# A change to a kernel

A Trainium2 kernel in raw Bass. Each change is traced through the code before it is run; then its result is given, and at the end why.

## The inputs

From the reference program:

~~~python
kernel_name = 'mk_gnn_preln_d4_gnn_r32_9e9c52'
~~~

The reference program's inputs, by name, type and shape:

~~~text
x: float32 [3125, 32]
src: int32 [103125]
dst: int32 [103125]
edge_attr_2: float32 [103125, 2]
edge_attr_3: float32 [103125, 3]
L0_gnn_w: float32 [4, 32, 32]
L0_gnn_fc_w: float32 [1, 64]
L0_gnn_fc_b: float32 [1]
L0_gnn_bias: float32 [32]
L1_gnn_W1_l: float32 [32, 64]
L1_gnn_b1: float32 [64]
L1_gnn_W1_r: float32 [32, 64]
L1_gnn_W2_l: float32 [64, 32]
L1_gnn_b2: float32 [32]
L1_gnn_W2_r: float32 [64, 32]
L2_gnn_g: float32 [32, 96]
L2_gnn_mu: float32 [3, 2]
L2_gnn_sigma: float32 [3, 2]
L2_gnn_root: float32 [32, 32]
L2_gnn_bias: float32 [32]
L3_gnn_stn1_w: float32 [125, 1, 64]
L3_gnn_stn1_b: float32 [64]
L3_gnn_stn2_w: float32 [125, 64, 64]
L3_gnn_stn2_b: float32 [64]
L3_gnn_stn3_w: float32 [64, 64]
L3_gnn_stn3_b: float32 [64]
L3_gnn_stn4_w: float32 [64, 3]
L3_gnn_stn4_b: float32 [3]
L3_gnn_conv_w: float32 [125, 32, 32]
L3_gnn_conv_b: float32 [32]
~~~

## The kernel

This version passes the check below. Parts that the changes do not touch are left out, as marked.

~~~python
from contextlib import ExitStack
import concourse.bass as bass
from concourse import mybir
F32 = mybir.dt.float32
I32 = mybir.dt.int32
BF16 = mybir.dt.bfloat16
ALU = mybir.AluOpType
ACT = mybir.ActivationFunctionType
AX = mybir.AxisListType
P = 128
N = 3125
E = 103125
NB = -(-N // P)
NP = NB * P
NH = NB + 1
HB = 13
STEPS = E // (HB * P) + 1
EP = STEPS * HB * P
# ... lines 19 to 21 left out
TB = 32
QUARTERS = 4
F = 32
FAR = F + 5 + 64
# ... lines 26 to 29 left out
        self.blocks = 2 * pairs
# ... lines 31 to 39 left out
class Chain:
    def __init__(self, eng, sem):
        self.eng, self.sem, self.n = eng, sem, 0
    def step(self, ins):
        ins.then_inc(self.sem, 1)
        self.n += 1
        self.eng.wait_ge(self.sem, self.n)
    def restart(self):
        self.eng.sem_clear(self.sem)
        self.n = 0
def new_sem(nc, c, name):
    handle = nc.alloc_semaphore(name)
    c.callback(nc.release_semaphore, handle)
    c.callback(nc.gpsimd.sem_clear, handle)
    return handle
def rows_sem(nc, name):
    return nc.alloc_semaphore(name)
def stage_setup(nc, g, ins):
    R, D = g.R, g.D
    with ExitStack() as c:
        sb = lambda name, shape, dt: c.enter_context(nc.sbuf_tensor(name, shape, dt))
        sem = lambda name: new_sem(nc, c, name)
        iota_i = sb("su_iota_i", [P, P], I32)
# ... lines 63 to 76 left out
        steps = sem("su_steps")
        with nc.Block() as block:
            @block.gpsimd
            def _(pool):
                nc.gpsimd.iota(iota_i[:], [[1, P]], base=0, channel_multiplier=0).then_inc(iotas, 1)
                nc.gpsimd.iota(pidx_i[:], [[0, 1]], base=0, channel_multiplier=1).then_inc(iotas, 1)
                nc.gpsimd.iota(node_i[:], [[P, NH]], base=0, channel_multiplier=1).then_inc(iotas, 1)
                nc.gpsimd.memset(zeros[:], 0.0).then_inc(fills, 1)
                nc.gpsimd.memset(pad_key[:], PAD_KEY).then_inc(fills, 1)
            @block.vector
            def _(dve):
# ... lines 88 to 91 left out
                nc.vector.memset(g.ones[:], 1.0)
                nc.vector.memset(g.zero_bf[:], 0.0)
# ... lines 94 to 99 stand in the diff
                    nc.vector.tensor_scalar(pg_i[:, k:k + 1], pidx_i[:], o.shift, None, ALU.logical_shift_right)
                ch.step(nc.vector.tensor_scalar(cg_i[:], iota_i[:], R.shift, None, ALU.logical_shift_right))
# ... lines 102 to 110 left out
            def _(sp):
# ... lines 112 to 116 left out
                for name in ("src", "dst"):
                    sp.dma_start(g.pad[name][E:EP].rearrange("(p f) -> p f", p=1), pad_key[:]).then_inc(copied, 16)
                for name, width in (("edge_attr_3", 3), ("edge_attr_2", 2)):
                    sp.dma_start(g.pad[name][E * width:EP * width].rearrange("(p f) -> p f", p=1),
                                 zeros[0:1, 0:(EP - E) * width]).then_inc(copied, 16)
                for o, fill in ((R, fill_r), (D, fill_d)):
# ... lines 123 to 128 stand in the diff
        sb = lambda name, shape, dt: c.enter_context(nc.sbuf_tensor(name, shape, dt))
# ... lines 130 to 139 stand in the diff
            def _(sp):
                for k in keys:
                    sp.dma_start(g.key_i[k][:].rearrange("p (s j) -> p s j", j=HB),
                                 g.pad[k].rearrange("(s p j) -> p s j", p=P, j=HB)).then_inc(loaded, 16)
# ... lines 144 to 150 stand in the diff
                dve.wait_ge(loaded, 64)
                for k in keys:
                    ch.step(nc.vector.tensor_copy(g.key_f[k][:], g.key_i[k][:]))
                    ch.step(nc.vector.tensor_scalar(lo_i[:], g.key_i[k][:], P - 1, None, ALU.bitwise_and))
# ... lines 155 to 167 stand in the diff
                    for slot in range(4):
                        dve.wait_ge(counted, i * 4 + (slot - 3))
# ... lines 170 to 174 left out
            def _(pe):
                for cnt in count:
                    nc.tensor.matmul(cnt[:], g.zero_bf[:], g.zero_bf[:, 0:NH], start=True, stop=False)
                with pe.Fori(0, STEPS // 2) as i:
# ... lines 179 to 185 stand in the diff
                    nc.tensor.matmul(cnt[:], g.zero_bf[:], g.zero_bf[:, 0:NH],
                                     start=False, stop=True).then_inc(counted, 1)
def stage_starts(nc, g):
    with ExitStack() as c:
        sb = lambda name, shape, dt: c.enter_context(nc.sbuf_tensor(name, shape, dt))
        sem = lambda name: new_sem(nc, c, name)
# ... lines 192 to 201 left out
        steps, needed, summed = sem("st_steps"), sem("st_needed"), sem("st_summed")
        ready, scattered = sem("st_ready"), rows_sem(nc, "st_scattered")
        with nc.Block() as block:
# ... lines 205 to 240 left out
            def _(pe):
                for n, o in enumerate(g.orders):
                    pe.wait_ge(needed, n + 1)
                    nc.tensor.matmul(ps_in[:], g.below[:], need[:], start=True, stop=True)
                    nc.tensor.matmul(ps_tot[:], g.ones[:], need[:], start=True, stop=True).then_inc(summed, 1)
            @block.gpsimd
            def _(pool):
                for n, o in enumerate(g.orders):
                    pool.wait_ge(ready, n + 1)
                    for b in range(NB):
                        pool.indirect_dma_start(
                            out=o.first[:, :], out_offset=bass.IndirectOffsetOnAxis(ap=mark[n][:, b:b + 1], axis=0),
# ... lines 253 to 259 stand in the diff
        sb = lambda name, shape, dt: c.enter_context(nc.sbuf_tensor(f"so_{o.name}_{name}", shape, dt))
        ps = lambda name, shape: c.enter_context(nc.psum_tensor(f"so_{o.name}_{name}", shape, F32))
# ... lines 262 to 271 stand in the diff
        pick = sb("pick", [P, HB, NH], F32)
        slot = sb("slot", [P, HB], F32)
# ... lines 274 to 278 left out
        ps_hist = [ps(f"hist{i}", [P, HB, NH]) for i in two]
        ps_look = [ps(f"look{i}", [P, HB, NH]) for i in two]
# ... lines 281 to 301 stand in the diff
            def _(dve):
                ch = Chain(dve, steps)
# ... lines 304 to 316 stand in the diff
                                                              g.before[:], ALU.is_equal, ALU.mult, accum_out=rank[b][:, j:j + 1])
                    last.then_inc(row_used, 1)
# ... lines 319 to 325 left out
                        ch.step(ins)
                    dve.sem_inc(tables, 1)
# ... lines 328 to 334 stand in the diff
                    ch.step(nc.vector.tensor_copy(slot_i[:], slot[:]))
                    ch.step(nc.vector.tensor_scalar(part_i[:], slot_i[:], P - 1, None, ALU.bitwise_and))
# ... lines 337 to 339 left out
                    if not first:
                        dve.wait_ge(scattered[b], turn * (16 * HB))
                    nc.vector.scalar_tensor_tensor(place[b][:], part[:], float(o.tiles), slot[:], ALU.mult, ALU.add)
# ... lines 343 to 385 stand in the diff
                with pool.Fori(0, half) as i:
                    for b in two:
                        pool.wait_ge(placed, i * 2 + (b + 1))
                        pool.sem_inc(taken, 1)
# ... lines 390 to 394 left out
                for b in two:
                    pool.wait_ge(scattered[b], half * 16 * HB)
def stage_chunks(nc, g):
    with ExitStack() as c:
        sb = lambda name, shape, dt=F32: c.enter_context(nc.sbuf_tensor(name, shape, dt))
        sem = lambda name: new_sem(nc, c, name)
        first = {o.name: sb(f"ck_first_{o.name}", [P, o.chunks // P]) for o in g.orders}
# ... lines 402 to 406 left out
        loaded, steps, made, stored = sem("ck_loaded"), sem("ck_steps"), sem("ck_made"), sem("ck_stored")
# ... lines 408 to 431 left out
def stage_spread(nc, g, name, table, width, to):
    per = g.R.chunks // P
    with ExitStack() as c:
        rows = c.enter_context(nc.sbuf_tensor(f"{name}_rows", [P, per, width], F32))
# ... lines 436 to 438 left out
            def _(pool):
                for j in range(per):
                    pool.indirect_dma_start(out=rows[:, j, :], out_offset=None, in_=table[:, :],
                                            in_offset=bass.IndirectOffsetOnAxis(ap=g.chunk_row[:, j:j + 1], axis=0)).then_inc(got, 16)
            @block.sync
            def _(sp):
                sp.wait_ge(got, 16 * per)
                sp.dma_start(to.rearrange("(p f) w -> p (f w)", p=P), rows[:].rearrange("p f w -> p (f w)")).then_inc(stored, 16)
                sp.wait_ge(stored, 16)
# ... lines 448 to 452 left out
            def _(pool):
                for b in range(NB):
                    pool.indirect_dma_start(out=to[:, b, :], out_offset=None, in_=sums[:, :],
                                            in_offset=bass.IndirectOffsetOnAxis(ap=o.last[:, b:b + 1], axis=0)).then_inc(got, 16)
                pool.wait_ge(got, 16 * NB)
def stage_collect_quarters(nc, g, name, sums, to):
    o = g.D
    last_row = (o.chunks // QUARTERS - 1) * QUARTERS
    with ExitStack() as c:
# ... lines 462 to 464 left out
        loaded, steps = new_sem(nc, c, f"{name}_loaded"), new_sem(nc, c, f"{name}_steps")
# ... lines 466 to 468 left out
            def _(pool):
                for b in range(NB):
                    pool.indirect_dma_start(out=to[:, b, :], out_offset=None, in_=sums[:, :],
                                            in_offset=bass.IndirectOffsetOnAxis(ap=o.last[:, b:b + 1], axis=0)).then_inc(got, 16)
            @block.sync
            def _(sp):
                sp.dma_start(ends[:].rearrange("p q f -> p (q f)"), sums[last_row:last_row + QUARTERS - 1, :]
                             .rearrange("q f -> (q f)").unsqueeze(0).to_broadcast([P, (QUARTERS - 1) * F])).then_inc(loaded, 16)
# ... lines 477 to 488 left out
    per = o.tiles // QUARTERS
    with ExitStack() as c:
        sb = lambda nm, shape, dt=F32: c.enter_context(nc.sbuf_tensor(f"ga_{nm}", shape, dt))
        sem = lambda nm: new_sem(nc, c, f"ga_{nm}")
        rec = sb("rec", [P, o.tiles, o.words], I32)
        mu, scale, diff = sb("mu", [P, 3, 2]), sb("scale", [P, 3, 2]), sb("diff", [P, per, 3, 2])
        loaded, steps, dists, done = sem("loaded"), sem("steps"), sem("dists"), sem("done")
# ... lines 496 to 498 left out
            def _(sp):
                sp.dma_start(rec[:].rearrange("p t w -> p (t w)"), o.rec.rearrange("(p t) w -> p (t w)", p=P)).then_inc(loaded, 16)
                for to, view in ((mu, mu_in), (scale, sigma_in)):
                    sp.dma_start(to[:].rearrange("p k d -> p (k d)"),
                                 view.rearrange("k d -> (k d)").unsqueeze(0).to_broadcast([P, 6])).then_inc(loaded, 16)
                sp.wait_ge(loaded, 48)
# ... lines 505 to 519 left out
            def _(act):
                act.wait_ge(dists, 1)
                flat = gauss[:].rearrange("p t q k -> p (t q k)")
                nc.scalar.activation(flat, flat, ACT.Exp, scale=-0.5).then_inc(done, 1)
                act.wait_ge(done, 1)
def stage_dense(nc, g, name, src, k, weights, width, dst, weight_parts):
    G5 = 5
    with ExitStack() as c:
        sb = lambda nm, shape, dt=F32: c.enter_context(nc.sbuf_tensor(f"{name}_{nm}", shape, dt))
        sem = lambda nm: new_sem(nc, c, f"{name}_{nm}")
        rows = sb("rows", [P, G5, k])
        cols = sb("cols", [k, G5, P])
        ps_t = [c.enter_context(nc.psum_tensor(f"{name}_ps_t{i}", [k, 4, P], F32)) for i in range(2)]
        ps_o = c.enter_context(nc.psum_tensor(f"{name}_ps_o", [P, G5, width], F32))
        loaded, staged, turned, copied, done, taken, seen = (
            sem(n) for n in ("loaded", "staged", "turned", "copied", "done", "taken", "seen"))
        with nc.Block() as block:
            @block.sync
            def _(sp):
                for to, view in weight_parts:
                    sp.dma_start(to, view).then_inc(loaded, 16)
                if weight_parts:
                    sp.wait_ge(loaded, 16 * len(weight_parts))
            @block.vector
            def _(dve):
                with dve.Fori(0, NB // G5) as i:
                    nc.vector.tensor_copy(rows[:], src[:, bass.ds(i * G5, G5), 0:k]).then_inc(staged, 1)
                    dve.wait_ge(done, i + 1)
                    nc.vector.tensor_copy(dst[:, bass.ds(i * G5, G5), :], ps_o[:]).then_inc(taken, 1)
                    dve.wait_ge(taken, i + 1)
# ... lines 550 to 564 left out
            def _(act):
                with act.Fori(0, NB // G5) as i:
                    act.wait_ge(turned, i + 1)
                    nc.scalar.copy(cols[:, 0:4, :], ps_t[0][:])
                    nc.scalar.copy(cols[:, 4:5, :], ps_t[1][:, 0:1, :]).then_inc(copied, 1)
# ... lines 570 to 584 left out
        sb = lambda nm, shape: c.enter_context(nc.sbuf_tensor(f"{name}_{nm}", shape, F32))
# ... lines 586 to 591 left out
        sb = lambda name, shape, dt=F32: c.enter_context(nc.sbuf_tensor(name, shape, dt))
        sem = lambda name: new_sem(nc, c, name)
# ... lines 594 to 596 left out
        loaded, steps, zeroed = sem("a0_loaded"), sem("a0_steps"), sem("a0_zeroed")
# ... lines 598 to 600 left out
            def _(pool):
                nc.gpsimd.memset(g.x[:], 0.0).then_inc(zeroed, 1)
# ... lines 603 to 611 left out
            def _(dve):
                ch = Chain(dve, steps)
                dve.wait_ge(loaded, 64)
                for half in range(2):
                    ch.step(nc.vector.tensor_mul(prod[:], w[:], fc[:, half * F:(half + 1) * F].unsqueeze(1).to_broadcast([F, 4, F])))
                    ch.step(nc.vector.tensor_reduce(g.att_w[:, half * 4:half * 4 + 4], prod[:], AX.X, ALU.add))
def stage_attention_tables(nc, g, ins):
    with ExitStack() as c:
        sb = lambda name, shape, dt=F32: c.enter_context(nc.sbuf_tensor(name, shape, dt))
        sem = lambda name: new_sem(nc, c, name)
        row = sb("a1_row", [P, NB, FAR])
# ... lines 623 to 625 left out
        loaded, steps, made, stored = sem("a1_loaded"), sem("a1_steps"), sem("a1_made"), sem("a1_stored")
        with nc.Block() as block:
            @block.sync
            def _(sp):
                sp.dma_start(fc_b[:], ins["L0_gnn_fc_b"].rearrange("(a b) -> a b", a=1).to_broadcast([P, 1])).then_inc(loaded, 16)
                sp.wait_ge(made, 1)
                sp.dma_start(node_rows(g.att_table), row[:]).then_inc(stored, 16)
                sp.dma_start(node_rows(g.near_table), near[:]).then_inc(stored, 16)
                sp.wait_ge(stored, 32)
# ... lines 635 to 646 left out
    C8, S = o.per_tile, o.chunk
    with ExitStack() as c:
        sb = lambda name, shape, dt=F32: c.enter_context(nc.sbuf_tensor(f"at_{name}", shape, dt))
        ps = lambda name, shape: c.enter_context(nc.psum_tensor(f"at_{name}", shape, F32))
        sem = lambda name: new_sem(nc, c, f"at_{name}")
        two = range(2)
# ... lines 653 to 661 left out
        spread = sb("spread", [P, TB, 4, C8])
        sums = [sb(f"sums{b}", [F + 1, 4, TB, C8]) for b in two]
# ... lines 664 to 669 left out
        steps, taken, terms = sem("steps"), sem("taken"), sem("terms")
        turned, shifts, probs, turned_back, spreads, summed, copied = (
            sem(n) for n in ("turned", "shifts", "probs", "turned_back", "spreads", "summed", "copied"))
# ... lines 673 to 677 left out
                def load(n, b):
                    sp.dma_start(rec[b][:], rec_v[:, bass.ds(n * TB, TB), :]).then_inc(rec_in[b], 16)
                    for h in range(4):
                        sp.dma_start(near[b][h * TB:(h + 1) * TB, :], near_v[h, bass.ds(n * TB, TB), :],
                                     allow_slow_non_contiguous=True).then_inc(near_in[b], 16)
# ... lines 683 to 782 left out
        sb = lambda name, shape, dt=F32: c.enter_context(nc.sbuf_tensor(f"af_{name}", shape, dt))
        sem = lambda name: new_sem(nc, c, f"af_{name}")
        top, keep, upto = sb("top", [4, V]), sb("keep", [4, V]), sb("upto", [4, V])
        decay = sb("decay", [4, V])
        loaded, steps, differences, exps, made, stored = (sem(n) for n in ("loaded", "steps", "differences", "exps", "made", "stored"))
# ... lines 788 to 810 left out
            def _(act):
                act.wait_ge(differences, 1)
                nc.scalar.activation(top[:], top[:], ACT.Exp).then_inc(exps, 1)
                act.wait_ge(differences, 2)
                nc.scalar.activation(decay[:], decay[:], ACT.Exp).then_inc(exps, 1)
def stage_attention_join(nc, g):
# ... lines 817 to 819 left out
    with ExitStack() as c:
        sb = lambda name, shape, dt=F32: c.enter_context(nc.sbuf_tensor(f"aj_{name}", shape, dt))
        sem = lambda name: new_sem(nc, c, f"aj_{name}")
        two = range(2)
# ... lines 824 to 826 left out
        run = [sb(f"run{b}", [F + 1, 4, V]) for b in two]
        rows = [sb(f"rows{b}", [P, parts, W]) for b in two]
        ps_rows = c.enter_context(nc.psum_tensor("aj_ps_rows", [P, parts, 256], F32))
        loaded, out = [sem(f"loaded{b}") for b in two], [sem(f"out{b}") for b in two]
        steps, scanned, turned, copied, seen = (sem(n) for n in ("steps", "scanned", "turned", "copied", "seen"))
# ... lines 832 to 834 left out
                def load(n, b):
                    sp.dma_start(raw[b][:].rearrange("f h v -> f (h v)"),
                                 g.att_raw[:, bass.ds(n * (4 * V), 4 * V)]).then_inc(loaded[b], 16)
                    for src, to in ((g.factor, factor), (g.decay, decay)):
                        sp.dma_start(to[b][:], src[:, bass.ds(n * V, V)].unsqueeze(0).to_broadcast([F + 1, 4, V])).then_inc(loaded[b], 16)
# ... lines 840 to 893 left out
        steps = new_sem(nc, c, "am_steps")
# ... lines 895 to 903 left out
class Spline:
    K = 125
    def __init__(self, nc, c, g, name, fin, fout, sums, stored=None, near=None):
        o = g.R
        self.nc, self.g, self.o, self.fin, self.fout, self.sums = nc, g, o, fin, fout, sums
# ... lines 909 to 916 left out
        sb = lambda nm, shape, dt=F32: c.enter_context(nc.sbuf_tensor(f"{name}_{nm}", shape, dt))
        ps = lambda nm, shape: c.enter_context(nc.psum_tensor(f"{name}_{nm}", shape, F32))
        sem = lambda nm: new_sem(nc, c, f"{name}_{nm}")
# ... lines 920 to 926 left out
        self.up, self.down = sb("up", [P, TB * 3, 5]), sb("down", [P, TB * 3, 5])
        self.pair = sb("pair", [P, TB, 25])
        self.basis = [sb(f"basis{k}", [P, self.HT, K]) for k in range(2)]
        self.lows, self.highs, self.floor, self.roof = (sb(n, [P, 5]) for n in ("lows", "highs", "floor", "roof"))
        self.spread_to = [sb(f"spread{k}", [P, self.XT, fin, C8]) for k in range(2)]
        self.outer = sb("outer", [K, fin, V])
        self.run, self.carry = sb("run", [fout, V]), sb("carry", [fout, 1])
# ... lines 934 to 943 left out
        self.loaded = [sem(f"loaded{b}") for b in range(self.bufs)]
        self.loads = 16 * (1 + (stored is not None) + (near is not None))
        self.const, self.keep_in, self.out = sem("const"), sem("keep_in"), sem("out")
        self.shifts, self.positions, self.bases, self.spreads = sem("shifts"), sem("positions"), sem("bases"), sem("spreads")
# ... lines 948 to 951 left out
    def begin_sync(self, sp, weights):
        sp.dma_start(self.w[:], weights).then_inc(self.const, 16)
    def load(self, sp, m, b):
        sp.dma_start(self.rec[b][:], self.rec_v[:, bass.ds(m * TB, TB), :]).then_inc(self.loaded[b], 16)
        if self.stored is not None:
            sp.dma_start(self.far[b][:], self.stored[:, bass.ds(m * TB, TB), :]).then_inc(self.loaded[b], 16)
        if self.near is not None:
            sp.dma_start(self.shift[b][:], self.near[bass.ds(m * self.V, self.V), :].rearrange("(t c) d -> c t d", c=self.C8)).then_inc(self.loaded[b], 16)
# ... lines 960 to 962 left out
        for k, (lo, hi) in enumerate(((ends, 0.0), (-ends, 0.0), (0.0, 0.0), (0.0, -ends), (0.0, ends))):
# ... lines 964 to 988 left out
        up, down = self.up, self.down
# ... lines 990 to 1005 left out
    def spread(self, dve, m, b, steps):
# ... lines 1007 to 1013 left out
    def scan(self, dve, ch, m):
# ... lines 1015 to 1021 left out
    def begin_tensor(self, pe):
        pe.wait_ge(self.const, 16)
        pe.sem_inc(self.products, 1)
        pe.sem_inc(self.made, 1)
        pe.sem_inc(self.turned, 1)
# ... lines 1027 to 1031 left out
    def outer_products(self, pe, m):
        ring = len(self.ps_outer)
        for t in range(TB):
# ... lines 1035 to 1038 left out
            if self.fin == 1:
                if t == 0:
                    pe.wait_ge(self.outers, m + 1)
                to = self.ps_outer[0][:, 0, t * self.C8:(t + 1) * self.C8]
            else:
                if t >= ring:
                    pe.wait_ge(self.outers, m * TB + (t - ring + 2))
                to = self.ps_outer[t % ring][:].rearrange("k f c -> k (f c)")
# ... lines 1047 to 1049 left out
    def through_weights(self, pe, m):
        pe.wait_ge(self.outers, m + 2 if self.fin == 1 else m * TB + (TB + 1))
        pe.wait_ge(self.scanned, m + 1)
        for f in range(self.fin):
            last = self.nc.tensor.matmul(self.ps_out[:], self.w[:, f, :], self.outer[:, f, :], start=(f == 0), stop=(f == self.fin - 1))
        last.then_inc(self.made, 1)
    def turn(self, pe, m):
        pe.wait_ge(self.scanned, m + 2)
        pe.wait_ge(self.copied, m + 1)
        pe.sem_inc(self.seen, 1)
        for q in range(self.parts):
            last = self.nc.tensor.transpose(self.ps_rows[:, q, :], self.run[:, q * P:(q + 1) * P], self.g.ident[0:self.fout, 0:self.fout])
        last.then_inc(self.turned, 1)
    def load_marks(self, act, m):
        act.dma_start(self.keep[:], self.keep_v[:, bass.ds(m * self.V, self.V)].to_broadcast([self.fout, self.V])).then_inc(self.keep_in, 16)
    def begin_scalar(self, act):
        self.load_marks(act, 0)
        act.sem_inc(self.outers, 1)
        act.sem_inc(self.copied, 1)
        act.sem_inc(self.out, 16)
    def copy_products(self, act, m):
# ... lines 1071 to 1078 left out
    def store_rows(self, act, m):
        act.wait_ge(self.turned, m + 2)
        act.wait_ge(self.out, m * 16 + 16)
        self.nc.scalar.copy(self.rows[:], self.ps_rows[:]).then_inc(self.copied, 1)
        act.wait_ge(self.copied, m + 2)
        act.dma_start(self.sums[bass.ds(m * self.V, self.V), :].rearrange("(q p) w -> p q w", p=P), self.rows[:]).then_inc(self.out, 16)
        self.load_marks(act, m + 1)
# ... lines 1086 to 1131 stand in the diff
        steps, taken = new_sem(nc, c, f"{name}_steps"), new_sem(nc, c, f"{name}_taken")
        o, two = g.R, range(2)
        with nc.Block() as block:
            @block.sync
            def _(sp):
# ... lines 1137 to 1139 left out
                with sp.Fori(1, o.pairs) as i:
                    for b in two:
                        sp.wait_ge(sl.spreads, i * (2 * sl.XS) + ((b - 1) * sl.XS + 1))
                        sl.load(sp, i * 2 + b, b)
            @block.gpsimd
            def _(pool):
                with pool.Fori(0, o.pairs) as i:
                    for b in two:
                        pool.wait_ge(sl.loaded[b], i * sl.loads + sl.loads)
                        pool.sem_inc(taken, 1)
# ... lines 1150 to 1153 left out
            def _(dve):
                ch = Chain(dve, steps)
                first, rest = range(2), range(2, sl.XS)
# ... lines 1157 to 1191 left out
            def _(act):
                sl.begin_scalar(act)
                with act.Fori(0, o.blocks) as n:
                    sl.copy_products(act, n)
                    sl.store_rows(act, n)
                sl.end_scalar(act)
def stage_aggregate(nc, g, name, table, sums, gauss=None, sl=None, sl_from=0, sl_count=0, sl_weights=None):
    o = g.D
    Q = QUARTERS
# ... lines 1201 to 1204 left out
    per = o.tiles // Q
    with ExitStack() as c:
        sb = lambda nm, shape, dt=F32: c.enter_context(nc.sbuf_tensor(f"{name}_{nm}", shape, dt))
        ps = lambda nm, shape: c.enter_context(nc.psum_tensor(f"{name}_{nm}", shape, F32))
        sem = lambda nm: new_sem(nc, c, f"{name}_{nm}")
        two = range(2)
# ... lines 1211 to 1214 left out
        run = [sb(f"run{b}", [Q * F, V]) for b in two]
# ... lines 1216 to 1218 left out
        loaded, out = ([sem(f"{n}{b}") for b in two] for n in ("loaded", "out"))
        gathered = [rows_sem(nc, f"{name}_gathered{b}") for b in two]
        steps, taken, seen = sem("steps"), sem("taken"), sem("seen")
# ... lines 1222 to 1227 left out
                def load(n, b):
                    sp.dma_start(rec[b][:].rearrange("p q t w -> p q (t w)"),
                                 rec_v[:, :, bass.ds(n * GT, GT), :].rearrange("p q t w -> p q (t w)")).then_inc(loaded[b], 16)
                    for q in range(Q):
                        marks = o.keep[bass.ds(n * V + q * (o.chunks // Q), V)]
                        sp.dma_start(keep[b][q * F:(q + 1) * F, :], marks.rearrange("(a v) -> a v", a=1).to_broadcast([F, V])).then_inc(loaded[b], 16)
# ... lines 1234 to 1370 left out
def stage_nodes(nc, g, name, biases, work, stores=()):
    with ExitStack() as c:
        sb = lambda nm, shape: c.enter_context(nc.sbuf_tensor(f"{name}_{nm}", shape, F32))
        sem = lambda nm: new_sem(nc, c, f"{name}_{nm}")
        rows = [sb(f"bias{k}", [P, view.shape[0]]) for k, view in enumerate(biases)]
        t = NormBuffers(nc, c, name)
        loaded, steps, finished, stored, act_in, act_out = (
            sem(n) for n in ("loaded", "steps", "finished", "stored", "act_in", "act_out"))
        calls = []
        with nc.Block() as block:
# ... lines 1381 to 1390 left out
            def _(dve):
# ... lines 1392 to 1394 left out
                def act_in_place(ap, func):
                    calls.append((ap, func))
                    dve.sem_inc(act_in, 1)
                    dve.wait_ge(act_out, len(calls))
                work(ch, rows, act_in_place, t)
                dve.sem_inc(finished, 1)
            @block.scalar
            def _(act):
                for k, (ap, func) in enumerate(calls):
                    act.wait_ge(act_in, k + 1)
                    nc.scalar.activation(ap, ap, func).then_inc(act_out, 1)
def layers(nc, g, ins, out):
    bc = lambda ap, width: ap.unsqueeze(1).to_broadcast([P, NB, width])
    per_node = lambda ap, width: ap.unsqueeze(2).to_broadcast([P, NB, width])
    def elu(ch, act, to, tmp):
        ch.step(nc.vector.tensor_scalar(tmp, to, 0.0, None, ALU.min))
        act(tmp, ACT.Exp)
        ch.step(nc.vector.tensor_scalar(tmp, tmp, -1.0, None, ALU.add))
        ch.step(nc.vector.scalar_tensor_tensor(to, to, 0.0, tmp, ALU.max, ALU.add))
# ... lines 1414 to 1427 stand in the diff
            elu(ch, act, g.spline_h[:], tmp[:])
            ch.step(nc.vector.tensor_mul(g.spline_h[:], g.spline_h[:], per_node(g.valid[:], 64)))
# ... lines 1430 to 1438 left out
    c, sb = scope()
# ... lines 1440 to 1450 left out
    with cs:
        sl = Spline(nc, cs, g, "p_2", 64, 64, g.sums_r64, stored=g.far_64)
# ... lines 1453 to 1455 left out
        c, sb = scope()
        with c:
            got, hid, both = sb("l1_got", [P, NB, F]), sb("l1_hid", [P, NB, 64]), sb("l1_both", [P, NB, 64])
# ... lines 1459 to 1484 left out
        c, sb = scope()
# ... lines 1486 to 1494 left out
    c, sb = scope()
# ... lines 1496 to 1506 left out
    c, sb = scope()
    with c:
# ... lines 1509 to 1511 left out
        with c2:
            tmp, hid2, w3, w4 = sb2("l3_tmp2", [P, NB, 64]), sb2("l3_hid2", [P, NB, 64]), sb2("l3_w3", [64, 64]), sb2("l3_w4", [64, 3])
            t3, row = sb2("l3_t3", [P, NB, 3]), sb2("l3_row", [P, NB, F + 3])
# ... lines 1515 to 1542 left out
def build(nc, ins, out):
    g = Shared()
    g.R = Order("r", 16, 4, 19)
    g.D = Order("d", 4, 3, 15)
    g.orders = (g.R, g.D)
# ... lines 1548 to 1553 stand in the diff
            o.key, o.other, o.attr = key, other, attr
            o.rec = dram(f"rec_{o.name}", [o.slots, o.words], I32)
            o.first = dram(f"first_{o.name}", [o.chunks, 1])
# ... lines 1557 to 1568 left out
        g.sums_d, g.table_96 = dram("sums_d", [g.D.chunks, F]), dram("table_96", [NP, 3 * F])
        g.far_64 = dram("far_64", [P, g.R.tiles, 64])
# ... lines 1571 to 1577 stand in the diff
        g.crossing = sb("crossing", [P, QUARTERS - 1, NB])
        g.degree = {k: sb(f"degree_{k}", [P, NH]) for k in ("src", "dst")}
        stage_setup(nc, g, ins)
        with ExitStack() as cs:
            sbs = lambda name, shape, dt=F32: cs.enter_context(nc.sbuf_tensor(name, shape, dt))
# ... lines 1583 to 1595 stand in the diff
_INS = ["x", "src", "dst", "edge_attr_2", "edge_attr_3", "L0_gnn_w", "L0_gnn_fc_w", "L0_gnn_fc_b", "L0_gnn_bias",
        "L1_gnn_W1_l", "L1_gnn_b1", "L1_gnn_W1_r", "L1_gnn_W2_l", "L1_gnn_b2", "L1_gnn_W2_r",
# ... lines 1598 to 1615 left out
~~~

## The check

Each version is built for the chip and then run in the instruction-level simulator with its race detector on. The run must end, and the outputs must be finite and agree with the reference within bounds. A version can fail by a data race, a semaphore race, a deadlock, NaN or inf, wrong values, a read of memory that it has not written, or a refusal by the build. The simulator fills memory that was never written with NaN and refuses most reads of bytes that still belong to an earlier tile.

## Change 1, to the kernel above

~~~diff
--- before.py
+++ after.py
@@ -94,6 +94,8 @@
                 dve.wait_ge(iotas, 3)
                 nc.vector.tensor_copy(g.iota_row[:], iota_i[:])
                 ch.step(nc.vector.tensor_copy(g.pidx[:], pidx_i[:]))
+                nc.vector.tensor_copy(g.digits[:], iota_i[:].unsqueeze(2).to_broadcast([P, P, HB]))
+                nc.vector.tensor_scalar(g.minus_pidx[:], g.pidx[:], -1.0, None, ALU.mult)
                 ch.step(nc.vector.tensor_copy(node_f[:], node_i[:]))
                 nc.vector.tensor_scalar(g.valid[:], node_f[:, 0:NB], float(N), None, ALU.is_lt)
                 for k, o in enumerate((R, D)):
@@ -123,6 +125,9 @@
                     sp.dma_start(o.rec.rearrange("(p t) w -> p (t w)", p=P), fill[:]).then_inc(copied, 16)
                     sp.dma_start(o.first.rearrange("(p f) w -> p (f w)", p=P), zeros[:, 0:o.chunks // P]).then_inc(copied, 16)
                 sp.wait_ge(copied, 12 * 16)
+def one_hot(nc, g, to, digit):
+    shape = [P, to.shape[1], HB]
+    return nc.vector.tensor_tensor(to[:], g.digits[:, 0:shape[1], :], digit.unsqueeze(1).to_broadcast(shape), ALU.is_equal)
 def stage_histogram(nc, g):
     keys = ("src", "dst")
     with ExitStack() as c:
@@ -130,10 +135,10 @@
         sem = lambda name: new_sem(nc, c, name)
         lo_i = sb("hi_lo_i", [P, STEPS * HB], I32)
         hi_i = sb("hi_hi_i", [P, STEPS * HB], I32)
-        lo1 = [sb(f"hi_lo1_{i}", [P, HB, P], BF16) for i in range(4)]
-        hi1 = [sb(f"hi_hi1_{i}", [P, HB, NH], BF16) for i in range(4)]
+        lo1 = [sb(f"hi_lo1_{i}", [P, P, HB], BF16) for i in range(4)]
+        hi1 = [sb(f"hi_hi1_{i}", [P, NH, HB], BF16) for i in range(4)]
         count = [c.enter_context(nc.psum_tensor(f"hi_count_{k}", [P, NH], F32)) for k in keys]
-        loaded, steps = sem("hi_loaded"), sem("hi_steps")
+        loaded, steps, split = sem("hi_loaded"), sem("hi_steps"), sem("hi_split")
         onehots, counted = sem("hi_onehots"), sem("hi_counted")
         with nc.Block() as block:
             @block.sync
@@ -144,7 +149,11 @@
                 for name, width in (("edge_attr_3", 3), ("edge_attr_2", 2)):
                     sp.dma_start(g.attr[name][:].rearrange("p (s j) -> p s j", j=HB * width),
                                  g.pad[name].rearrange("(s p j) -> p s j", p=P, j=HB * width)).then_inc(loaded, 16)
-                sp.wait_ge(loaded, 64)
+                for n, k in enumerate(keys):
+                    sp.wait_ge(split, n + 1)
+                    sp.dma_start(g.pad_lo[k].rearrange("(s p j) -> p s j", p=P, j=HB),
+                                 g.lo[k][:].rearrange("p (s j) -> p s j", j=HB)).then_inc(loaded, 16)
+                sp.wait_ge(loaded, 96)
             @block.vector
             def _(dve):
                 ch = Chain(dve, steps)
@@ -155,13 +164,11 @@
                     ch.step(nc.vector.tensor_scalar(hi_i[:], g.key_i[k][:], 7, None, ALU.logical_shift_right))
                     ch.step(nc.vector.tensor_copy(g.lo[k][:], lo_i[:]))
                     ch.step(nc.vector.tensor_copy(g.hi[k][:], hi_i[:]))
+                    dve.sem_inc(split, 1)
                 def half(step, slot, k):
                     cols = bass.ds(step * HB, HB)
-                    nc.vector.tensor_tensor(lo1[slot][:], g.iota_row[:].unsqueeze(1).to_broadcast([P, HB, P]),
-                                            g.lo[k][:, cols].unsqueeze(2).to_broadcast([P, HB, P]), ALU.is_equal)
-                    nc.vector.tensor_tensor(hi1[slot][:], g.iota_row[:, 0:NH].unsqueeze(1).to_broadcast([P, HB, NH]),
-                                            g.hi[k][:, cols].unsqueeze(2).to_broadcast([P, HB, NH]),
-                                            ALU.is_equal).then_inc(onehots, 1)
+                    one_hot(nc, g, lo1[slot], g.lo[k][:, cols])
+                    one_hot(nc, g, hi1[slot], g.hi[k][:, cols]).then_inc(onehots, 1)
                 for slot in range(4):
                     half(slot // 2, slot, keys[slot % 2])
                 with dve.Fori(1, STEPS // 2) as i:
@@ -179,7 +186,7 @@
                     for slot in range(4):
                         pe.wait_ge(onehots, i * 4 + (slot + 1))
                         for j in range(HB):
-                            last = nc.tensor.matmul(count[slot % 2][:], lo1[slot][:, j, :], hi1[slot][:, j, :],
+                            last = nc.tensor.matmul(count[slot % 2][:], lo1[slot][:, :, j], hi1[slot][:, :, j],
                                                     start=False, stop=False)
                         last.then_inc(counted, 1)
                 for cnt in count:
@@ -253,7 +260,7 @@
                             in_=g.ones[:, 0:1], in_offset=None, bounds_check=o.chunks - 1,
                             oob_is_err=False).then_inc(scattered, 16)
                 pool.wait_ge(scattered, 2 * NB * 16)
-def stage_sort(nc, g, o):
+def stage_sort(nc, g, o, ones_weights=None):
     W = o.words
     A = W - 1
     with ExitStack() as c:
@@ -262,10 +269,11 @@
         sem = lambda name: new_sem(nc, c, f"so_{o.name}_{name}")
         two = range(2)
         row = [sb(f"row{i}", [P, P * HB], I32) for i in two]
-        row_lo = sb("row_lo", [P, P * HB], I32)
+        low = [sb(f"low{i}", [P, P * HB], BF16) for i in two]
+        apart = sb("apart", [P, P * HB], BF16)
         lo_t = [sb(f"lo_t{i}", [P, P, HB], F32) for i in two]
-        lo1 = [sb(f"lo1{i}", [P, HB, P], BF16) for i in two]
-        hi1 = [sb(f"hi1{i}", [P, HB, NH], BF16) for i in two]
+        lo1 = [sb(f"lo1{i}", [P, P, HB], BF16) for i in two]
+        hi1 = [sb(f"hi1{i}", [P, NH, HB], BF16) for i in two]
         same = sb("same", [P, HB, P], BF16)
         rank = [sb(f"rank{i}", [P, HB], F32) for i in two]
         table = [sb(f"table{i}", [P, HB + 1, NH], F32) for i in two]
@@ -281,21 +289,45 @@
         row_in = [sem(f"row_in{i}") for i in two]
         row_used, onehots, hist, tables, looked = sem("row_used"), sem("onehots"), sem("hist"), sem("tables"), sem("looked")
         looks_read, placed, taken = sem("looks_read"), sem("placed"), sem("taken")
+        low_in = [sem(f"low_in{i}") for i in two]
+        apart_made, lows_made = sem("apart_made"), sem("lows_made")
         scattered = [rows_sem(nc, f"so_{o.name}_scattered{i}") for i in two]
         steps = sem("steps")
         half = STEPS // 2
+        sl = None
+        spans = [(1, half - 1, 0)]
+        if ones_weights is not None:
+            sl = Spline(nc, c, g, "p_1", 1, ones_weights.shape[2], g.sums_r64)
+            both = sl.o.blocks - 1 - (half - 2)
+            assert 0 < both < half - 2
+            spans = [(1, 1 + both, 2), (1 + both, half - 1, 1)]
+        def block_of(i, b, per, first):
+            return i * 2 + (b - 1) if per == 2 else i + first
         with nc.Block() as block:
             @block.sync
             def _(sp):
                 def load(step, b):
-                    src = g.pad[o.key][bass.ds(step * (P * HB), P * HB)]
-                    sp.dma_start(row[b][:], src.rearrange("(a f) -> a f", a=1).to_broadcast([P, P * HB])).then_inc(row_in[b], 16)
+                    along = lambda of: of[bass.ds(step * (P * HB), P * HB)].rearrange("(a f) -> a f", a=1).to_broadcast([P, P * HB])
+                    sp.dma_start(low[b][:], along(g.pad_lo[o.key])).then_inc(low_in[b], 16)
+                    sp.dma_start(row[b][:], along(g.pad[o.key])).then_inc(row_in[b], 16)
+                def next_load(step, b):
+                    sp.wait_ge(row_used, step - 1)
+                    sp.wait_ge(apart_made, step - 1)
+                    load(step, b)
                 for b in two:
                     load(b, b)
-                with sp.Fori(1, half) as i:
-                    for b in two:
-                        sp.wait_ge(row_used, i * 2 + (b - 1))
-                        load(i * 2 + b, b)
+                if sl:
+                    sl.begin_sync(sp, ones_weights)
+                    sl.load(sp, 0, 0)
+                for b in two:
+                    next_load(b + 2, b)
+                for lo, hi, per in spans:
+                    with sp.Fori(lo, hi) as i:
+                        for b in two:
+                            next_load(i * 2 + (b + 2), b)
+                            if b < per:
+                                sp.wait_ge(sl.spreads, block_of(i, b, per, both) + 1)
+                                sl.load(sp, block_of(i, b, per, both), 0)
                 sp.wait_ge(row_in[0], 16 * half)
                 sp.wait_ge(row_in[1], 16 * half)
             @block.vector
@@ -304,13 +336,8 @@
                 def digits(step, b, turn, first):
                     cols = bass.ds(step * HB, HB)
                     dve.wait_ge(row_in[b], turn * 16 + 16)
-                    nc.vector.tensor_tensor(lo1[b][:], g.iota_row[:].unsqueeze(1).to_broadcast([P, HB, P]),
-                                            g.lo[o.key][:, cols].unsqueeze(2).to_broadcast([P, HB, P]), ALU.is_equal)
-                    nc.vector.tensor_tensor(hi1[b][:], g.iota_row[:, 0:NH].unsqueeze(1).to_broadcast([P, HB, NH]),
-                                            g.hi[o.key][:, cols].unsqueeze(2).to_broadcast([P, HB, NH]),
-                                            ALU.is_equal).then_inc(onehots, 1)
-                    ch.step(nc.vector.tensor_scalar(row_lo[:], row[b][:], P - 1, None, ALU.bitwise_and))
-                    nc.vector.tensor_scalar(lo_t[b][:].rearrange("p e j -> p (e j)"), row_lo[:], g.pidx[:], None, ALU.is_equal)
+                    one_hot(nc, g, lo1[b], g.lo[o.key][:, cols])
+                    one_hot(nc, g, hi1[b], g.hi[o.key][:, cols]).then_inc(onehots, 1)
                     keys = row[b][:].rearrange("p (e j) -> p e j", j=HB)
                     for j in range(HB):
                         last = nc.vector.scalar_tensor_tensor(same[:, j, :], keys[:, :, j], g.key_f[o.key][:, bass.ds(step * HB + j, 1)],
@@ -328,7 +355,7 @@
                 def places(step, b, turn, first):
                     cols = bass.ds(step * HB, HB)
                     dve.wait_ge(looked, step + 1)
-                    nc.vector.tensor_mul(pick[:], ps_look[b][:], hi1[b][:]).then_inc(looks_read, 1)
+                    nc.vector.tensor_mul(pick[:], ps_look[b][:], hi1[b][:].rearrange("p k j -> p j k")).then_inc(looks_read, 1)
                     dve.wait_ge(looks_read, step + 1)
                     ch.step(nc.vector.tensor_reduce(slot[:], pick[:], AX.X, ALU.add))
                     ch.step(nc.vector.tensor_add(slot[:], slot[:], rank[b][:]))
@@ -343,43 +370,94 @@
                     nc.vector.tensor_copy(rec[b][:, :, 0], g.key_i[o.other][:, cols])
                     nc.vector.tensor_copy(rec[b][:, :, 1:W].bitcast(F32),
                                           g.attr[o.attr][:, bass.ds(step * (HB * A), HB * A)].rearrange("p (j a) -> p j a", a=A)).then_inc(placed, 1)
+                def spline_block(m):
+                    sl.scan(dve, ch, m - 1)
+                    sl.points(dve, ch, m, 0, m)
+                    sl.spread(dve, m, 0, [0])
                 digits(0, 0, 0, True)
                 digits(1, 1, 0, False)
                 places(0, 0, 0, True)
                 ch.restart()
                 digits(2, 0, 1, False)
                 places(1, 1, 0, True)
-                with dve.Fori(1, half - 1) as i:
-                    ch.restart()
-                    digits(i * 2 + 1, 1, i, False)
-                    places(i * 2, 0, i, False)
-                    digits(i * 2 + 2, 0, i + 1, False)
-                    places(i * 2 + 1, 1, i, False)
+                if sl:
+                    sl.begin_vector(dve, ch)
+                    sl.points(dve, ch, 0, 0, 0)
+                    sl.spread(dve, 0, 0, [0])
+                for lo, hi, per in spans:
+                    with dve.Fori(lo, hi) as i:
+                        ch.restart()
+                        for b in two:
+                            digits(i * 2 + (b + 1), 1 - b, i + b, False)
+                            places(i * 2 + b, b, i, False)
+                            if b < per:
+                                spline_block(block_of(i, b, per, both))
                 ch.restart()
                 digits(STEPS - 1, 1, half - 1, False)
                 places(STEPS - 2, 0, half - 1, False)
+                if sl:
+                    sl.scan(dve, ch, sl.o.blocks - 1)
                 places(STEPS - 1, 1, half - 1, False)
             @block.tensor
             def _(pe):
                 def histograms(step, b):
                     pe.wait_ge(onehots, step + 1)
                     for j in range(HB):
-                        last = nc.tensor.matmul(ps_hist[b][:, j, :], lo1[b][:, j, :], hi1[b][:, j, :], start=True, stop=True)
+                        last = nc.tensor.matmul(ps_hist[b][:, j, :], lo1[b][:, :, j], hi1[b][:, :, j], start=True, stop=True)
                     last.then_inc(hist, 1)
                 def lookups(step, b):
                     pe.wait_ge(tables, step + 1)
+                    pe.wait_ge(lows_made, step + 1)
                     for j in range(HB):
                         last = nc.tensor.matmul(ps_look[b][:, j, :], lo_t[b][:, :, j], table[b][:, j, :], start=True, stop=True)
                     last.then_inc(looked, 1)
-                histograms(0, 0)
-                lookups(0, 0)
-                with pe.Fori(0, half - 1) as i:
-                    histograms(i * 2 + 1, 1)
-                    lookups(i * 2 + 1, 1)
-                    histograms(i * 2 + 2, 0)
-                    lookups(i * 2 + 2, 0)
+                def finish(m):
+                    sl.through_weights(pe, m)
+                    sl.turn(pe, m)
+                for step in range(3):
+                    histograms(step, step % 2)
+                    lookups(step, step % 2)
+                if sl:
+                    sl.begin_tensor(pe)
+                    sl.outer_products(pe, 0)
+                for lo, hi, per in spans:
+                    with pe.Fori(lo, hi) as i:
+                        for b in two:
+                            histograms(i * 2 + (b + 1), 1 - b)
+                            lookups(i * 2 + (b + 1), 1 - b)
+                            if b < per:
+                                finish(block_of(i, b, per, both) - 1)
+                                sl.outer_products(pe, block_of(i, b, per, both))
                 histograms(STEPS - 1, 1)
                 lookups(STEPS - 1, 1)
+                if sl:
+                    finish(sl.o.blocks - 1)
+            @block.scalar
+            def _(act):
+                def lows(step, b, turn, before=2):
+                    act.wait_ge(low_in[b], turn * 16 + 16)
+                    if before >= 1:
+                        act.wait_ge(lows_made, step)
+                    nc.scalar.activation(apart[:], low[b][:], ACT.Abs, bias=g.minus_pidx[:]).then_inc(apart_made, 1)
+                    act.wait_ge(apart_made, step + 1)
+                    if before >= 2:
+                        act.wait_ge(looked, step - 1)
+                    nc.scalar.activation(lo_t[b][:].rearrange("p e j -> p (e j)"), apart[:], ACT.Relu, bias=g.ones[:, 0:1], scale=-1.0).then_inc(lows_made, 1)
+                for step in range(4):
+                    lows(step, step % 2, step // 2, min(step, 2))
+                if sl:
+                    sl.begin_scalar(act)
+                    sl.copy_products(act, 0)
+                for lo, hi, per in spans:
+                    with act.Fori(lo, hi) as i:
+                        for b in two:
+                            lows(i * 2 + (b + 2), b, i + 1)
+                            if b < per:
+                                sl.store_rows(act, block_of(i, b, per, both) - 1)
+                                sl.copy_products(act, block_of(i, b, per, both))
+                if sl:
+                    sl.store_rows(act, sl.o.blocks - 1)
+                    sl.end_scalar(act)
             @block.gpsimd
             def _(pool):
                 bound = pool.to_reg(o.slots - 1)
@@ -1086,46 +1164,6 @@
     def end_scalar(self, act):
         act.wait_ge(self.out, 16 * self.o.blocks + 16)
         act.wait_ge(self.keep_in, 16 * self.o.blocks + 16)
-def stage_spline_ones(nc, g, name, weights, fout, sums):
-    with ExitStack() as c:
-        sl = Spline(nc, c, g, name, 1, fout, sums)
-        steps = new_sem(nc, c, f"{name}_steps")
-        blocks = g.R.blocks
-        with nc.Block() as block:
-            @block.sync
-            def _(sp):
-                sl.begin_sync(sp, weights)
-                sl.load(sp, 0, 0)
-                with sp.Fori(1, blocks) as m:
-                    sp.wait_ge(sl.spreads, m + 1)
-                    sl.load(sp, m, 0)
-            @block.vector
-            def _(dve):
-                ch = Chain(dve, steps)
-                sl.begin_vector(dve, ch)
-                sl.points(dve, ch, 0, 0, 0)
-                sl.spread(dve, 0, 0, [0])
-                with dve.Fori(1, blocks) as m:
-                    ch.restart()
-                    sl.points(dve, ch, m, 0, m)
-                    sl.spread(dve, m, 0, [0])
-                    sl.scan(dve, ch, m - 1)
-                ch.restart()
-                sl.scan(dve, ch, blocks - 1)
-            @block.tensor
-            def _(pe):
-                sl.begin_tensor(pe)
-                with pe.Fori(0, blocks) as m:
-                    sl.outer_products(pe, m)
-                    sl.through_weights(pe, m)
-                    sl.turn(pe, m)
-            @block.scalar
-            def _(act):
-                sl.begin_scalar(act)
-                with act.Fori(0, blocks) as m:
-                    sl.copy_products(act, m)
-                    sl.store_rows(act, m)
-                sl.end_scalar(act)
 def stage_spline_gathered(nc, g, name, weights, fin, fout, sums, table, near):
     with ExitStack() as c:
         sl = Spline(nc, c, g, name, fin, fout, sums, near=near)
@@ -1414,14 +1452,12 @@
     def scope():
         c = ExitStack()
         return c, (lambda name, shape: c.enter_context(nc.sbuf_tensor(name, shape, F32)))
-    stage_chunks(nc, g)
     def spline_mean(ch, to, bias, width):
         ch.step(nc.vector.tensor_mul(to, to, per_node(g.R.inv_degree[:], width)))
         ch.step(nc.vector.tensor_add(to, to, bc(bias, width)))
     c, sb = scope()
     with c:
         g.spline_h, tmp = sb("l3_h1", [P, NB, 64]), sb("l3_tmp1", [P, NB, 64])
-        stage_spline_ones(nc, g, "p_1", ins["L3_gnn_stn1_w"], 64, g.sums_r64)
         stage_collect(nc, g, "c_p1", g.R, g.sums_r64, 64, g.spline_h)
         def work(ch, rows, act, t):
             spline_mean(ch, g.spline_h[:], rows[0][:], 64)
@@ -1548,6 +1584,7 @@
     with ExitStack() as c:
         dram = lambda name, shape, dt=F32: nc.dram_tensor(name, shape, dt, kind="Internal").ap()
         sb = lambda name, shape, dt=F32: c.enter_context(nc.sbuf_tensor(name, shape, dt))
+        g.pad_lo = {k: dram(f"pad_lo_{k}", [EP], BF16) for k in ("src", "dst")}
         g.pad = {"src": dram("pad_src", [EP], I32), "dst": dram("pad_dst", [EP], I32),
                  "edge_attr_3": dram("pad_attr_3", [EP * 3]), "edge_attr_2": dram("pad_attr_2", [EP * 2])}
         for o, key, other, attr in ((g.R, "src", "dst", "edge_attr_3"), (g.D, "dst", "src", "edge_attr_2")):
@@ -1571,7 +1608,8 @@
         g.sums_r64, g.sums_r32 = dram("sums_r64", [V, 64]), dram("sums_r32", [V, F])
         g.shift_table, g.shift_chunk = dram("shift_table", [NP, 3]), dram("shift_chunk", [V, 3])
         g.R.mask_t = sb("mask_t", [g.R.per_tile, P])
-        g.iota_row, g.pidx = sb("iota_row", [P, P]), sb("pidx", [P, 1])
+        g.iota_row, g.pidx, g.minus_pidx = sb("iota_row", [P, P]), sb("pidx", [P, 1]), sb("minus_pidx", [P, 1])
+        g.digits = sb("digits", [P, P, HB], BF16)
         g.ident, g.below, g.before = sb("ident", [P, P]), sb("below", [P, P]), sb("before", [P, P])
         g.ones, g.zero_bf = sb("ones", [P, P]), sb("zero_bf", [P, P], BF16)
         g.valid = sb("valid", [P, NB])
@@ -1583,13 +1621,14 @@
             cols = STEPS * HB
             g.key_i = {k: sbs(f"key_i_{k}", [P, cols], I32) for k in ("src", "dst")}
             g.key_f = {k: sbs(f"key_f_{k}", [P, cols]) for k in ("src", "dst")}
-            g.lo = {k: sbs(f"lo_{k}", [P, cols]) for k in ("src", "dst")}
-            g.hi = {k: sbs(f"hi_{k}", [P, cols]) for k in ("src", "dst")}
+            g.lo = {k: sbs(f"lo_{k}", [P, cols], BF16) for k in ("src", "dst")}
+            g.hi = {k: sbs(f"hi_{k}", [P, cols], BF16) for k in ("src", "dst")}
             g.attr = {"edge_attr_3": sbs("attr_3", [P, cols * 3]), "edge_attr_2": sbs("attr_2", [P, cols * 2])}
             stage_histogram(nc, g)
             stage_starts(nc, g)
-            for o in g.orders:
-                stage_sort(nc, g, o)
+            stage_sort(nc, g, g.R)
+            stage_chunks(nc, g)
+            stage_sort(nc, g, g.D, ones_weights=ins["L3_gnn_stn1_w"])
         g.x, g.h = sb("x_nodes", [P, NB, F]), sb("h_nodes", [P, NB, F])
         g.att_w, g.att = sb("att_w", [F, 8]), sb("att", [P, NB, 8])
         layers(nc, g, ins, out)
~~~

### Trace

1. The diff, hunk by hunk.
 - Setup: writes `g.digits` (bf16 [P,P,HB]) and `g.minus_pidx`.
 - New `one_hot`, layout [P, n, HB].
 - Histogram: `lo1`/`hi1` transposed, semaphore `split`, two stores to `g.pad_lo`, final wait 96, matmul slices `[:, :, j]`.
 - `stage_sort` buffers and semaphores: `low`, `apart`, `low_in`, `apart_made`, `lows_made`, optional `Spline`, `spans`.
 - Sort sync queue: `next_load` and spline loads.
 - Sort vector: `row_lo` and the DVE write of `lo_t` removed; `pick` reads `hi1` rearranged; `spline_block` added.
 - Sort tensor: three steps peeled, `finish` and `outer_products` added.
 - Sort scalar: new `lows` and spline copies.
 - `stage_spline_ones` and its call removed; `stage_chunks` moved between the two sorts; `g.lo`/`g.hi` become BF16; `g.pad_lo` added.

2. Constants. NB = 25, NH = 26. 61·1664 = 101504, so STEPS = 62, half = 31 and EP = 103168. `Order("r", 16, 4, 19)` with `self.blocks = 2 * pairs` suggests 38 blocks, taking the last number as pairs. Then `both` = 37 − 29 = 8, the assertion holds, and the spans are (1,9,2) and (9,30,1).

3. Setup. Is `g.pidx` complete before `minus_pidx` reads it? Its copy is inside `ch.step`, which waits. `digits` reads `iota_i` after `wait_ge(iotas, 3)` and is first read in a later block. Values 0..127 are exact in bf16.

4. One-hots. `g.digits[:, 0:26, :]` against `digit.unsqueeze(1)` gives `to[p,k,j] = (k == digit[p,j])`. PE takes `lo1[:, :, j]` and `hi1[:, :, j]`, 128 and 26 columns with a 26-byte step: the old matrices. Dim 0 remains the partition. `pick` is [P, HB, NH], matching `"p k j -> p j k"`; only `ps_look` is in PSUM.

5. Histogram store. Does the store race with the copy into `g.lo`? The copy is a `ch.step`, and `dve.sem_inc(split, 1)` follows its wait. Can the new 16s satisfy DVE's `wait_ge(loaded, 64)` early? They are issued only after `split`, which follows that wait. Total 64 + 32 = 96, equal to the last wait. `pad_lo` is written as `(s p j)`, the order in which `pad` is read.

6. New `lo_t`. Element (p, e·13+j) is relu(1 − |lo − p|): 1 when equal, 0 for distances 1..127. `apart` holds integers up to 127, exact in bf16. Both biases are [P,1] SBUF operands, and ScalarE may read them.

7. Sync of `lows`. `apart` reuse: `wait_ge(lows_made, step)` waits for the previous reader. Read after write: `wait_ge(apart_made, step + 1)`. For `lo_t[b]` reuse, step 2 waits looked ≥ 1, which is lookup 0; step 4 waits looked ≥ 3, lookup 2; step 61 waits looked ≥ 60, lookup 59. PE waits `lows_made` ≥ step+1 before reading. Steps 0..3 are explicit; i = 1 gives 4, 5 and i = 29 gives 60, 61, so 62 in all. Turn i+1 equals step//2.

8. Loads. Load s waits `row_used` and `apart_made` ≥ s−1, the use of s−2. Load 4 waits 3, load 61 waits 60. Two DMAs in flight on one semaphore would make a partial count ambiguous, but the preceding load on `row_in[b]` was waited for by DVE before `row_used` rose, and on `low_in[b]` by ScalarE before `apart_made` rose. Finals: `row_in` 31·16 = 496; ScalarE waits `low_in` to 496 too.

9. Removed DVE chain step after the one-hots: did it protect something? `hi1` is read in `places` after `looked`, behind PE's wait on `onehots`. Rewriting `hi1[0]` in digits(2) comes after places(0), which waits `looks_read`. For `lo1[0]`, places(0)'s `looked` wait also puts histogram 0 behind it, since PE matmuls complete in program order. `same` of successive steps is separated by the `ch.step` calls that end the table section. No lost order appears, though lines 319 to 325 are left out.

10. Block coverage. i=1 gives blocks 1, 2; i=8 gives 15, 16; i=9 gives 17; i=29 gives 37. Block 0 is before the loops. Final scan, finish and store take 37. `out`: 16 + 38·16 matches `end_scalar`; marks are loaded 39 times, also matching.

11. Deadlock at i=1, b=0. Sync: load 4 needs `row_used` 3 (digits 2, pre-loop), then spreads ≥ 2, the removed block's count for m=1. DVE: digits(3) waits histogram 3, PE's first loop item; places(2) needs lookup 2, pre-loop; scan(0) needs `through_weights(0)`, which needs `outers` ≥ 2 from `copy_products(0)`, pre-loop on ScalarE. PE then waits scanned ≥ 2 in `turn(0)`, and scan(0) is DVE's next item. PE lookup 3 needs lows(3), pre-loop. ScalarE lows(4) needs looked ≥ 3, pre-loop; `store_rows(0)` follows turn(0); `copy_products(1)` follows spread(1), whose record load was issued.

12. b=1: load 5 needs `row_used` 4 (digits 3); lookup 4 needs lows(4), already done; lows(5) needs lookup 3, before finish(0). A middle trip, i=9, b=1, has no spline, and lookup 19 stays paired with digits(20)'s previous step: PE runs step 2i+b+1 = 20, needing lows(20) from the b=0 half. That half runs lows(2i+2) = 20, so the counts agree. Tail: lookup 61 needs digits(61), then finish(37), scan(37), places(61). No cycle.

13. Spline order. Scan(m−1) now precedes points(m), while it followed before. PE still runs outer, through, turn per block; ScalarE still copy, store. Could scan(m−1) need points(m)? `through_weights(m−1)` needs only block m−1's outers and earlier scans, so no. The exact internal waits of `points` and `spread` are left out.

14. Restart. Each loop body begins with `ch.restart()` and every chain increment is waited for, so the clear follows them. The second loop and tail restart too.

15. Moved stages. `stage_chunks` follows starts and the R sort; the spline reads R records and keep marks after it, and D's scatter targets D records. Whether `stage_chunks` reads D records is in left-out lines; the visible part allocates `first`.

16. Space. Histogram and lookup PSUM are 1352 B × 4, probably four banks. Spline adds rows, out and its outer ring; the ring size for fin=1 is left out, though its code uses only `ps_outer[0]`. In SBUF, keys and attributes are about 35 KB, sort buffers about 52 KB; the spline total cannot be formed.

17. Weighing. No printed line yields a race, wrong value or cycle. The riskiest new access is ScalarE's overwrite of `lo_t[b]`, closed by `act.wait_ge(looked, step - 1)`. Remaining doubt is PSUM space and the hidden `stage_chunks` and `Spline` lines. The forecast is a pass.

Verdict before the run: it passes the check (chance of passing: 77 in 100).

### Result

The version passed the check.

## Why change 1 passed

A near version failed with a data race:

~~~text
RaceCondition: Single-core race (core 0)
WRITE(p_1_rec0) without proper synchronization with prior op WRITE(p_1_rec0) that updates p_1_loaded0 to 272, but this WRITE only waited on p_1_loaded0 >= 256. Both are SDMA packets (numbered per (queue, engine) ring, over the whole run, in the order their producers registered them): prior is packets on HWDGE queue of SP (qSPDynamicHW) engines 0,1,2,3,4,5,6,7,8,9,10,11,12,13,14,15 (#207 on engine 0); current is packets on HWDGE queue of SP (qSPDynamicHW) engines 0,1,2,3,4,5,6,7,8,9,10,11,12,13,14,15 (#210 on engine 0): same ring (engine 0), but no packet from #207 up to (not including) #210 ca [cut]
[cut]
~~~

From that version to this one:

~~~diff
--- before.py
+++ after.py
@@ -303,5 +303,5 @@
             spans = [(1, 1 + both, 2), (1 + both, half - 1, 1)]
         def block_of(i, b, per, first):
-            return i * 2 + (b - 1) if per == 2 else i + (first - 1)
+            return i * 2 + (b - 1) if per == 2 else i + first
         with nc.Block() as block:
             @block.sync
~~~

The spline's 38 blocks now ride inside the D sort: block 0 before the loops, and the other 37 in spans `(1, 9, 2)` and `(9, 30, 1)`. The easiest place to break is the join, where the numbering passes from two blocks per trip to one. The two-per-trip branch, `i * 2 + (b - 1)`, ends at i = 8 with block 16. `i + first`, with `first` = 8, gives block 17 at i = 9 and block 37 at i = 29, so each block occurs once.

The near version's `i + (first - 1)` gives 16 again at i = 9. Its sync queue then repeats `sp.wait_ge(sl.spreads, 17)`, already met for the first load of block 16, and `sl.load` writes the single record buffer again. The message fits: the 17th load raises `p_1_loaded0` to 17 · 16 = 272, while the second write is ordered only behind 256, the load of block 15. SDMA completion is not ordered by a shared queue, as the Trainium skill's DMA page says, so nothing keeps the two writes apart.

The deciding rule is in the code: each wait counts blocks, so a reload of the one buffer is guarded only if its block number rises by one every time. `i + first` keeps that across the join.

On a chip. No chip run of this version is shown, and a pass in the simulator leaves that open.

The trace in hindsight. The forecast was right. Step 10 decided it by running the numbering over the join: 15, 16, then 17, and 37 at i = 29. Step 11 tied the load's wait to the same number. The 38 blocks of step 2 rested on the unseen `Order` constructor; the near run's 272 supports it, since a first repeat at block 16 needs `both` = 8. Step 13 left the waits inside `points` and `spread` open, step 15 the body of `stage_chunks`, and step 16 guessed at PSUM banks and had no spline total. The pass settles that the kernel builds with these buffers and that the checker finds no fault in those orders.

To carry over. When a second pipeline is folded into another's loop with a changing number of blocks per trip, compute the block index on both sides of each span boundary: a repeated number makes its count-based wait pass at once and leaves a single buffer's reload unguarded.
